# A change to a kernel

A Trainium2 kernel in raw Bass. Each change is traced through the code before it is run; then its result is given, and at the end why.

## The inputs

The reference program's inputs, by name, type and shape:

~~~text
x: float32 [16, 256, 256]
cond_512: float32 [16, 128]
L0_cond_k_aff_w: float32 [256, 128]
L0_cond_k_aff_b: float32 [256]
L0_cond_k_w: float32 [256, 256]
L0_cond_k_b: float32 [256]
L0_cond_o_aff_w: float32 [256, 128]
L0_cond_o_aff_b: float32 [256]
L0_cond_o_w: float32 [256, 256]
L0_cond_o_b: float32 [256]
L1_cond_weight: float32 [256, 256]
L1_cond_bias: float32 [256]
L1_cond_affine_w: float32 [256, 128]
L1_cond_affine_b: float32 [256]
L2_cond_down_project: float32 [256, 64]
L2_cond_down_gamma: float32 [128, 64]
L2_cond_down_beta: float32 [128, 64]
L2_cond_up_project: float32 [64, 256]
L2_cond_up_gamma: float32 [128, 256]
L2_cond_up_beta: float32 [128, 256]
L3_cond_W_dec: float32 [128, 7710]
L3_cond_b_dec: float32 [7710]
L3_cond_V: float32 [30, 256]
~~~

## The kernel

This version passes the check below. Parts that the changes do not touch are left out, as marked.

~~~python
from collections import namedtuple
from contextlib import ExitStack
import concourse.bass as bass
from concourse import mybir
ALU = mybir.AluOpType
ACT = mybir.ActivationFunctionType
AX_X = mybir.AxisListType.X
F32 = mybir.dt.float32
BF16 = mybir.dt.bfloat16
P = 128
LAYERS = 3
NEG = -1e30
EPS = 1e-8
CLAMP = 256.0
LEFT_PARTS = "hhhmml"
RIGHT_PARTS = "lmhhmh"
Step = namedtuple("Step", "i par uses")
def following(s):
    return Step(s.i + 1, 1 - s.par, s.uses + s.par)
def preceding(s):
    return Step(s.i - 1, 1 - s.par, s.uses - (1 - s.par))
def wait(eng, sem, count):
    if isinstance(count, int) and count <= 0:
        return
    eng.wait_ge(sem, count)
def held(eng, *values):
    return [v if isinstance(v, int) else eng.snap(v) for v in values]
def cond_resid_kernel(nc, x, cond, ka_w, ka_b, k_w, k_b, oa_w, oa_b, o_w, o_b, w1, b1, la_w, la_b,
                      down, dgamma, dbeta, up, ugamma, ubeta, w_dec, b_dec, v_mat, out):
    B, N, F = x.shape
    S = cond.shape[1]
    H = 16
    D = F // H
    KC = F // P
    RANK = v_mat.shape[0]
    HID = down.shape[1]
    NB = 2
    T = NB * N
    STEPS = B // NB
    Q = T // P
    CH = 4
    XT = 8
    G = T // XT
    GC = G // CH
    GAIN = 1.0 / float(S) ** 0.5
    PLACED = len(LEFT_PARTS) + len(RIGHT_PARTS)
    NDEC = w_dec.shape[1]
    UCH = 16
# ... lines 49 to 51 left out
    rows_dram = nc.dram_tensor("rows_dram", (B, 2 * HID + 2 * F), F32, kind="Internal").ap()
    u_dram = nc.dram_tensor("u_dram", (B, UCH * 512), F32, kind="Internal").ap()
    keys_dram = nc.dram_tensor("keys_dram", (2, 4, H, 2, D, G), F32, kind="Internal").ap()
    with ExitStack() as ctx:
        def sb(name, shape, dt=F32):
            return ctx.enter_context(nc.sbuf_tensor(name, shape, dt))
        def sem(name):
            return ctx.enter_context(nc.semaphore(name))
# ... lines 60 to 62 left out
        table_c = sb("table_c", [P, STEPS, 17])
        cur_a = sb("cur_a", [P, 8])
        cur_c = sb("cur_c", [P, 2, 17])
# ... lines 66 to 68 left out
        v_pad = sb("v_pad", [P, NB, F])
        u_all = sb("u_all", [P, B, KC, RANK])
        biases = sb("biases", [P, 9, KC])
# ... lines 72 to 82 left out
        rest = sb("rest", [P, KC, T])
# ... lines 84 to 95 left out
        x1 = sb("x1", [P, KC, T])
        x2 = sb("x2", [P, KC, T])
        x3 = sb("x3", [P, KC, T])
        act2 = sb("act2", [P, N])
        y3 = sb("y3", [P, N])
        out_sb = sb("out_sb", [P, Q, F])
        w_mod = [sb(f"w_mod{n}", [P, NB, KC, F]) for n in range(LAYERS)]
# ... lines 103 to 105 left out
        w_down = sb("w_down", [P, NB, KC, HID])
        w_up_pad = sb("w_up_pad", [P, NB, F])
        u_pad = sb("u_pad", [P, NB, KC, HID])
# ... lines 109 to 112 left out
        raw_c = raw[:, 3840:3968]
        aff_t = z[:, :, :, :].rearrange("p a g c -> p (a g c)")[:, 0:768].rearrange("p (l f) -> p l f", l=LAYERS)
        gb = x3[:, :, :].rearrange("p k t -> p (k t)")
        gamma_beta = gb[:, 0:640]
        row_sb = z_t[:, :, :, :].rearrange("p a g c -> p (a g c)")[:, 0:640]
        o_w_perm = y[:, :, :].rearrange("p k t -> p (k t)")[:, 0:512].rearrange("p (o c i) -> p o c i", o=KC, c=KC)
        w_dec_sb = gram[:, 1].rearrange("p a h t -> p (a h t)").bitcast(F32)[:, 0:NDEC]
        u_sb = o_rows[:, :, :, :].rearrange("p h x g -> p (h x g)").rearrange("p (k n) -> p k n", n=512)
        psum = ctx.enter_context(nc.psum_tensor("psum", [P, 8, 512], F32))
        SC, OB, PA, PC = 0, 2, 4, 6
        pa = psum[:, PA:PA + 2, :]
        pc = psum[:, PC:PC + 2, :]
        ld_k = sem("ld_k")
        ld_w = sem("ld_w")
        ld_g = sem("ld_g")
        ld_wdec = sem("ld_wdec")
        ld_pads = sem("ld_pads")
        ld_bias_k = sem("ld_bias_k")
        ld_bias = sem("ld_bias")
        ld_x = [sem(f"ld_x{p}") for p in range(2)]
        st_rows = sem("st_rows")
        st_u = sem("st_u")
        ld_u = sem("ld_u")
        ld_gate = sem("ld_gate")
        st_keys = [sem(f"st_keys{p}") for p in range(2)]
# ... lines 138 to 170 left out
        keys_ev = sem("keys_ev")
# ... lines 172 to 187 left out
        cur_c_set = sem("cur_c_set")
# ... lines 189 to 199 left out
        c3_mm = sem("c3_mm")
        act_done = sem("act_done")
        c4_mm = sem("c4_mm")
        x3_done = sem("x3_done")
        c5_mm = sem("c5_mm")
        y3_done = sem("y3_done")
        c6_mm = sem("c6_mm")
        x4_done = sem("x4_done")
        c7_mm = sem("c7_mm")
        out_ev = sem("out_ev")
        W_BANK = (2, 3, 2)
        SUM_BANK = (7, 1)
        DEM = (slice(0, 2 * B), slice(2 * B, 6 * B))
        block = ctx.enter_context(nc.Block())
        def perm(ap):
            return ap.rearrange("p (a c d) -> p c d a", a=H // 2, c=KC)
        def steps(eng, body):
            body(Step(0, 0, 0), "XPSB")
            body(Step(1, 1, 0), "XKPSBC")
            with eng.Fori(0, (STEPS - 4) // 2) as m:
                body(Step(2 * m + 2, 0, m + 1), "XKPSBC")
                body(Step(2 * m + 3, 1, m + 1), "XKPSBC")
            body(Step(STEPS - 2, 0, STEPS // 2 - 1), "KPSBC")
            body(Step(STEPS - 1, 1, STEPS // 2 - 1), "BC")
            body(Step(STEPS, 0, STEPS // 2), "C")
        @block.sync
        def _(sp):
            def load(dst, src, s):
                sp.dma_start(dst, src).then_inc(s, 16)
            def load_biases(which, s):
                with nc.allow_non_contiguous_dma(reason="bias columns"):
                    for n, v, permuted in which:
                        order = "(a c d) -> d a c" if permuted else "(c p) -> p c"
                        sizes = {"a": H // 2, "c": KC} if permuted else {"c": KC}
                        load(biases[:, n, :], v.rearrange(order, **sizes), s)
            def decoder_out():
                sp.wait_ge(su_u_ev, 4)
                for c in range(4):
                    dst = u_dram.rearrange("b (k c n) -> c b k n", c=4, n=512)[c]
                    if c < 3:
                        sp.dma_start(dst, u_sb[32 * c:32 * c + B, :, :]).then_inc(st_u, 16)
                    else:
                        sp.dma_start(dst[:, 0:3, :], u_sb[96:96 + B, 0:3, :]).then_inc(st_u, 16)
                        last = NDEC - (UCH - 1) * 512
                        sp.dma_start(dst[:, 3, 0:last], u_sb[96:96 + B, 3, 0:last]).then_inc(st_u, 16)
            def decoder_in():
                sp.wait_ge(st_u, 16 * 5)
                with nc.allow_non_contiguous_dma(reason="bias columns"):
                    for c in range(KC):
                        src = u_dram[:, c * P * RANK:(c + 1) * P * RANK].rearrange("b (p k) -> p b k", k=RANK)
                        sp.dma_start(u_all[:, :, c, :], src).then_inc(ld_u, 16)
                    for b in range(NB):
                        src = u_dram.rearrange("(s b) n -> b n s", b=NB)[b][F * RANK:(F + 1) * RANK, :]
                        sp.dma_start(ybias[64 * b:64 * b + RANK, :], src).then_inc(ld_u, 16)
            def gates(s):
                used, first = held(sp, 2 * s.i, NB * s.i)
                rows = rows_dram[bass.ds(first, NB), :]
                wait(sp, gate_mul, used)
                sp.dma_start(down_row[:, :, :, :].rearrange("p b a h -> p b (a h)"),
                             rows[:, 0:2 * HID].unsqueeze(0).to_broadcast([P, NB, 2 * HID])).then_inc(ld_gate, 16)
                gamma, beta = rows[:, 2 * HID:2 * HID + F], rows[:, 2 * HID + F:2 * HID + 2 * F]
                sp.dma_start(up_row[:, :], gamma.unsqueeze(1).to_broadcast([NB, HID, F])).then_inc(ld_gate, 16)
                for b in range(NB):
                    sp.dma_start(beta_pad[HID * b:HID * (b + 1), b, :], beta[b:b + 1, :].to_broadcast([HID, F]))\
                        .then_inc(ld_gate, 16)
            def mask_rows(par):
                for side in range(2):
                    sp.dma_start(gram[96:98, par, side],
                                 mask[96:98, side, :].unsqueeze(1).to_broadcast([2, H, T]))\
                        .then_inc(ld_mask[par], 16)
            def spread(a):
                evacuated, read, split, stored = held(sp, 4 * (a.i + 1), CH * (a.i - 1), a.i + 1, 64 * (a.uses + 1))
                sp.wait_ge(keys_ev, evacuated)
                def store_keys(q):
                    sp.dma_start(keys_dram[a.par, q].rearrange("j t d g -> d (j t) g"),
                                 keys[:, :, :].rearrange("p b (t q g) -> p (b t) q g", t=2, q=4)[:, :, q, :])\
                        .then_inc(st_keys[a.par], 16)
                start = isinstance(a.i, int) and a.i == 0
                if not start:
# ... lines 279 to 301 left out
            def load_x(a):
                first, used = held(sp, a.i * T, 2 * (a.i - 1))
                rows = x_rows[bass.ds(first, T), :].rearrange("(q p) f -> p q f", p=P)
                wait(sp, xt_mm, used)
                sp.dma_start(x_in[:, a.par], rows).then_inc(ld_x[a.par], 16)
            def body(s, stages):
                if "X" in stages:
                    load_x(following(following(s)))
                if "P" in stages:
                    spread(following(s))
                if isinstance(s.i, int) and s.i == 0:
                    decoder_in()
                if "B" in stages:
                    sp.wait_ge(o_ev, CH * (s.i + 1))
                    for t in range(CH):
                        sp.dma_start(o_t[:, :, t].rearrange("p k x g -> p k (x g)"),
                                     o_rows[32 * t:32 * t + D].rearrange("p h x g -> p h (x g)")).then_inc(ld_o, 16)
                    gates(s)
                if "C" in stages:
                    c = preceding(s)
                    first, ready = held(sp, c.i * T, 2 * (c.i + 1))
                    rows = out_rows[bass.ds(first, T), :].rearrange("(q p) f -> p q f", p=P)
                    sp.wait_ge(out_ev, ready)
                    sp.dma_start(rows, out_sb[:, :, :]).then_inc(st_out, 16)
# ... lines 326 to 348 left out
            steps(sp, body)
            sp.wait_ge(st_out, 16 * STEPS)
        @block.gpsimd
        def _(pool):
# ... lines 353 to 356 left out
            pool.memset(cond_t[:, :], 0.0).then_inc(pads_done, 1)
            pool.memset(v_pad[:, :, :], 0.0).then_inc(pads_done, 1)
            pool.memset(b_dec_c[:, :], 0.0).then_inc(pads_done, 1)
            pool.memset(ybias[:, :], 0.0).then_inc(pads_done, 1)
            pool.memset(u_pad[:, :, :, :], 0.0).then_inc(pads_done, 1)
            pool.memset(beta_pad[:, :, :], 0.0).then_inc(pads_done, 1)
            pool.memset(up_pad[:, :, :], 0.0).then_inc(pads_done, 1)
# ... lines 364 to 371 left out
            with nc.allow_non_contiguous_dma(reason="bias columns"):
                pool.wait_ge(pads_done, 7)
                for b in range(NB):
                    pool.dma_start(up_pad[HID * b:HID * (b + 1), b, :], up).then_inc(ld_pads, 16)
                    pool.dma_start(v_pad[64 * b:64 * b + RANK, b, :], v_mat).then_inc(ld_pads, 16)
                    pool.dma_start(b_dec_c[64 * b:64 * b + RANK, :],
                                   b_dec[F * RANK:(F + 1) * RANK].rearrange("(k o) -> k o", o=1))\
# ... lines 379 to 382 left out
            def normalise(s, n):
                pool.wait_ge(inv_done, CH * s.i + n + 1)
                pool.wait_ge(exp_done, CH * s.i + n + 1)
                b = n % 2
                pool.tensor_tensor(z[:, b], z[:, b], row_inv[:, b, :].unsqueeze(2).to_broadcast([P, GC, 32]),
                                   ALU.mult).then_inc(norm_done, 1)
            def residue(a):
                pool.wait_ge(h_done, a.i + 1)
                wait(pool, l_done, a.i)
                pool.tensor_tensor(rest[:, :, :], keys[:, :, :], part["h"][:, :, :], ALU.subtract)\
                    .then_inc(r1_done, 1)
            def modulate(n, c, col, done):
                styles = cur_c[:, c.par, col:col + 4].rearrange("p (k b) -> p b k", b=NB)
                pool.tensor_tensor(w_mod[n][:, :, :, :], w_t[:, n].unsqueeze(1).to_broadcast([P, NB, KC, F]),
                                   styles.unsqueeze(3).to_broadcast([P, NB, KC, F]), ALU.mult).then_inc(done, 1)
            def modulate_low_rank(c):
                pool.wait_ge(ld_gate, 64 * (c.i + 1))
                wait(pool, c4_mm, 2 * c.i)
                for b in range(NB):
                    gam = down_row[:, b, 0, :].unsqueeze(1).to_broadcast([P, KC, HID])
                    pool.tensor_tensor(w_down[:, b], down_sb[:, :, :], gam, ALU.mult).then_inc(gate_mul_p, 1)
                pool.tensor_tensor(w_up_pad[:, :, :], up_pad[:, :, :],
                                   up_row[:, :].unsqueeze(1).to_broadcast([P, NB, F]), ALU.mult)\
# ... lines 406 to 413 left out
            def body(s, stages):
                c = preceding(s)
                if "B" in stages:
                    normalise(s, 0)
                    normalise(s, 1)
                if "P" in stages:
                    residue(following(s))
                if "C" in stages:
                    modulate_low_rank(c)
                if "B" in stages:
                    normalise(s, 2)
                    normalise(s, 3)
                if "B" in stages:
                    pool.wait_ge(cur_c_set, s.i + 1)
                    wait(pool, c1_mm, 2 * s.i)
                    modulate(1, s, 0, wo_done)
                    wait(pool, c2_mm, 2 * s.i)
                    modulate(2, s, 8, w1_done)
                if isinstance(s.i, int) and s.i == 0:
                    pool.wait_ge(ld_u, 64)
                    pool.wait_ge(ld_pads, 16 * 8)
                    pool.tensor_tensor(table_c[:, :, 16], ybias[:, :], b_dec_c[:, :].to_broadcast([P, STEPS]),
                                       ALU.add).then_inc(su_uadd, 1)
                    pool.tensor_tensor(u_all[:, :, :, :], u_all[:, :, :, :],
                                       b_dec_t[:, :, :].rearrange("p c k -> p (c k)").unsqueeze(1)
                                       .to_broadcast([P, B, KC * RANK]).rearrange("p b (c k) -> p b c k", c=KC),
                                       ALU.add).then_inc(su_uadd, 1)
            pool.wait_ge(mask_done, 2)
            residue(Step(0, 0, 0))
# ... lines 443 to 446 left out
        def _(act):
            def weights(n):
                act.wait_ge(su_t, (2, 4, 5)[n])
                src = psum[:, W_BANK[n], :]
                act.activation(w_t[:, n].rearrange("p k f -> p (k f)"), src, ACT.Copy).then_inc(su_ev, 1)
                act.activation(w_sq[:, n].rearrange("p k f -> p (k f)"), src, ACT.Square).then_inc(su_sq, 1)
            def square_roots(n):
                act.wait_ge(su_var, n + 1)
                t = DEM[n]
                act.activation(eps_t[:, t], eps_t[:, t], ACT.Sqrt).then_inc(su_sqrt, 1)
            def x_evacuate(a):
                act.wait_ge(xt_mm, 2 * (a.i + 1))
                wait(act, k_mm, 2 * a.i)
                wait(act, res_done, 2 * a.i)
                act.activation(x_t[:, :, :], pa, ACT.Copy).then_inc(xt_ev, 1)
            def keys_evacuate(a):
                if isinstance(a.i, int) and a.i == 0:
                    act.wait_ge(ld_bias_k, 16 * 2)
                else:
                    before = preceding(a)
                    act.wait_ge(st_keys[before.par], 64 * (before.uses + 1))
                    act.wait_ge(r1_done, a.i)
                    act.wait_ge(h_done, a.i)
                act.wait_ge(cur_a_set, a.i + 1)
                for c in range(KC):
                    act.wait_ge(k_mm, 2 * a.i + c + 1)
                    for b in range(NB):
                        t = slice(N * b, N * (b + 1))
                        act.activation(keys[:, c, t], pa[:, c, t], ACT.Identity, bias=biases[:, 3, c:c + 1],
                                       scale=cur_a[:, 4 + 2 * c + b:5 + 2 * c + b]).then_inc(keys_ev, 1)
            def exponent(s, n):
                act.wait_ge(z_done, CH * s.i + n + 1)
                b = n % 2
                act.activation(z[:, b], z[:, b], ACT.Exp, scale=D ** -0.5).then_inc(exp_done, 1)
            def spread_diagonal(s, n):
                act.wait_ge(zt_done, CH * s.i + n + 1)
                wait(act, av_mm, CH * s.i + n - 1)
                if isinstance(s.i, int) and s.i == 0 and n == 0:
                    act.wait_ge(diag_zero, 1)
                b = n % 2
                for q in range(4):
                    r = slice(32 * q, 32 * q + 32)
                    act.activation(diag[r, b, :, r], z_t[r, b], ACT.Copy).then_inc(diag_done, 1)
            def evacuate_l1(c, o):
                act.wait_ge(c2_mm, 2 * c.i + o + 1)
                for b in range(NB):
                    t = slice(N * b, N * (b + 1))
                    k = 12 + 2 * o + b
                    act.activation(y[:, o, t], pc[:, o, t], ACT.Identity, bias=biases[:, 5, o:o + 1],
                                   scale=cur_c[:, c.par, k:k + 1]).then_inc(c2_ev, 1)
            def body(s, stages):
                c = preceding(s)
                if "B" in stages:
                    exponent(s, 1)
                if "K" in stages:
                    keys_evacuate(following(s))
                if "B" in stages:
                    spread_diagonal(s, 0)
                    spread_diagonal(s, 1)
                    exponent(s, 2)
                if "C" in stages:
                    act.wait_ge(cur_c_set, c.i + 1)
                    wait(act, x2_done, 2 * c.i)
                    evacuate_l1(c, 0)
                if "B" in stages:
                    exponent(s, 3)
                if "C" in stages:
                    evacuate_l1(c, 1)
                if "B" in stages:
                    spread_diagonal(s, 2)
                if "C" in stages:
                    act.wait_ge(c3_mm, c.i + 1)
                    wait(act, c4_mm, 2 * c.i)
                    act.activation(act2[:, :], pc[:, 0, 0:N], ACT.Relu).then_inc(act_done, 1)
                if "B" in stages:
                    spread_diagonal(s, 3)
                if "X" in stages:
                    x_evacuate(following(following(s)))
                if "C" in stages:
                    act.wait_ge(c5_mm, c.i + 1)
                    wait(act, c6_mm, 2 * c.i)
                    act.activation(y3[:, :], pc[:, 0, 0:N], ACT.Identity, bias=cur_c[:, c.par, 16:17])\
                        .then_inc(y3_done, 1)
                if "S" in stages:
                    exponent(following(s), 0)
                if "C" in stages:
                    wait(act, st_out, 16 * c.i)
                    for o in range(2):
                        act.wait_ge(c7_mm, 2 * c.i + o + 1)
                        act.activation(out_sb[:, 2 * o:2 * o + 2, :].rearrange("p q f -> p (q f)"), pc[:, o, :],
                                       ACT.Copy).then_inc(out_ev, 1)
            weights(0)
            x_evacuate(Step(0, 0, 0))
            square_roots(0)
            keys_evacuate(Step(0, 0, 0))
            x_evacuate(Step(1, 1, 0))
            weights(1)
            weights(2)
            act.wait_ge(su_rows, 1)
            act.activation(row_sb[0:32, 0:2 * HID], psum[0:32, 3, 0:2 * HID], ACT.Copy).then_inc(su_rows_ev, 1)
            act.activation(row_sb[0:32, 2 * HID:640], psum[0:32, 0, :], ACT.Copy).then_inc(su_rows_ev, 1)
            square_roots(1)
# ... lines 549 to 552 left out
        def _(dve):
            def by_step(ap):
                return ap.rearrange("p c (s b) -> p c s b", b=NB)
            def columns(table, at):
                return table[:, :, at:at + 4].rearrange("p s (c b) -> p c s b", b=NB)
            def styles(n, layers):
                k = slice(2 * layers.start, 2 * layers.stop)
                dve.wait_ge(su_style, n + 1)
                cols = psum[:, SUM_BANK[n], k.start * B:k.stop * B].rearrange("p (k b) -> p k b", b=B)
                dve.tensor_tensor(style[:, k, :], cols, biases[:, layers, :].rearrange("p l c -> p (l c)")
                                  .unsqueeze(2).to_broadcast([P, k.stop - k.start, B]), ALU.add).then_inc(su_st, 1)
                dve.wait_ge(su_st, 3 * n + 1)
                dve.tensor_tensor(style2[:, k, :], style[:, k, :], style[:, k, :], ALU.mult).then_inc(su_st, 1)
            def demodulations(n):
                t = DEM[n]
                dve.wait_ge(su_dem, n + 1)
                dve.tensor_scalar(eps_t[:, t], psum[:, SUM_BANK[n], 96 + t.start:96 + t.stop], EPS, None, ALU.add)\
                    .then_inc(su_var, 1)
                dve.wait_ge(su_sqrt, n + 1)
                dem = style2[:, :, :].rearrange("p k b -> p (k b)")
                dve.reciprocal(dem[:, t], eps_t[:, t]).then_inc(su_st, 1)
                dve.wait_ge(su_st, 3 * n + 3)
            def prepare_a(a):
                wait(dve, keys_ev, 4 * a.i)
                dve.tensor_copy(cur_a[:, :], table_a[:, a.i, :]).then_inc(cur_a_set, 1)
                dve.wait_ge(cur_a_set, a.i + 1)
                wait(dve, k_mm, 2 * a.i)
                for b in range(NB):
                    for c in range(KC):
                        dve.tensor_scalar(w_mod[0][:, b, c, :], w_t[:, 0, c, :],
                                          cur_a[:, 2 * c + b:2 * c + b + 1], None, ALU.mult).then_inc(wk_done, 1)
            def keep_x(a):
                dve.wait_ge(xt_ev, a.i + 1)
                for c in range(KC):
                    dve.tensor_scalar(x_res[:, a.par, c, :], x_t[:, c, :], biases[:, 4, c:c + 1], None, ALU.add)\
                        .then_inc(res_done, 1)
            def split_high(a):
                dve.wait_ge(keys_ev, 4 * (a.i + 1))
                if not (isinstance(a.i, int) and a.i == 0):
                    before = preceding(a)
                    dve.wait_ge(ld_gram[before.par], 16 * PLACED * (before.uses + 1))
                dve.tensor_copy(part["h"][:, :, :], keys[:, :, :]).then_inc(h_done, 1)
            def split_middle(a):
                dve.wait_ge(r1_done, a.i + 1)
                dve.tensor_copy(part["m"][:, :, :], rest[:, :, :]).then_inc(m_done, 1)
            def split_low(a):
                dve.wait_ge(m_done, a.i + 1)
                dve.tensor_tensor(part["l"][:, :, :], rest[:, :, :], part["m"][:, :, :], ALU.subtract)\
                    .then_inc(l_done, 1)
            def shift(s, n):
                k = CH * s.i + n
                b = n % 2
                dve.wait_ge(g_mm, k + 1)
                scores = psum[:, SC + b, :].rearrange("p (g j) -> p g j", j=32)
                dve.tensor_reduce(row_max[:, b, :], scores, AX_X, ALU.max).then_inc(max_done, 1)
                dve.wait_ge(max_done, k + 1)
                wait(dve, zt_done, k - 1)
                dve.tensor_tensor(z[:, b], scores, row_max[:, b, :].unsqueeze(2).to_broadcast([P, GC, 32]),
                                  ALU.subtract).then_inc(z_done, 1)
            def row_sums(s, n):
                k = CH * s.i + n
                b = n % 2
                dve.wait_ge(exp_done, k + 1)
                dve.tensor_reduce(row_sum[:, b, :], z[:, b], AX_X, ALU.add).then_inc(sum_done, 1)
                dve.wait_ge(sum_done, k + 1)
                wait(dve, norm_done, k - 1)
                dve.reciprocal(row_inv[:, b, :], row_sum[:, b, :]).then_inc(inv_done, 1)
            def transpose(s, n):
                k = CH * s.i + n
                b = n % 2
                dve.wait_ge(norm_done, k + 1)
                wait(dve, diag_done, 4 * (k - 1))
                dve.transpose(z_t[:, b].rearrange("p g j -> p (g j)"), z[:, b].rearrange("p g j -> p (g j)"))\
                    .then_inc(zt_done, 1)
            def o_evacuate(s, n):
                k = CH * s.i + n
                dve.wait_ge(av_mm, k + 1)
                if n == 0:
                    wait(dve, ld_o, 64 * s.i)
                    if isinstance(s.i, int) and s.i == 0:
                        dve.wait_ge(st_u, 16 * 5)
                src = psum[:, OB + n % 2, :].rearrange("p (r q h) -> p r q h", r=4, q=4)
                dst = o_rows[:, :, :, n * 4:n * 4 + 4].rearrange("p h (t q) r -> p r q (h t)", t=2)
                dve.tensor_copy(dst, src).then_inc(o_ev, 1)
            def add_l0(c, o):
                dve.wait_ge(c1_mm, 2 * c.i + o + 1)
                for b in range(NB):
                    t = slice(N * b, N * (b + 1))
                    k = 4 + 2 * o + b
                    last = dve.scalar_tensor_tensor(x1[:, o, t], pc[:, o, t], cur_c[:, c.par, k:k + 1],
                                                    x_res[:, c.par, o, t], ALU.mult, ALU.add)
                last.then_inc(x1_done, 1)
            def add_l1(c, o):
                dve.wait_ge(c2_ev, 4 * c.i + 2 * o + 2)
                dve.tensor_scalar(y[:, o, :], y[:, o, :], -CLAMP, CLAMP, ALU.max, ALU.min).then_inc(clip_done, 1)
                dve.wait_ge(clip_done, 2 * c.i + o + 1)
                dve.tensor_tensor(x2[:, o, :], y[:, o, :], x1[:, o, :], ALU.add).then_inc(x2_done, 1)
            def body(s, stages):
                c = preceding(s)
                a = following(s)
                if "B" in stages:
                    transpose(s, 0)
                    row_sums(s, 1)
                if "P" in stages:
                    split_high(a)
                if "C" in stages:
                    dve.wait_ge(cur_c_set, c.i + 1)
                    dve.wait_ge(res_done, 2 * (c.i + 1))
                    wait(dve, x2_done, 2 * c.i)
                    add_l0(c, 0)
                if "B" in stages:
                    transpose(s, 1)
                if "C" in stages:
# ... lines 666 to 675 left out
                    row_sums(s, 3)
                    transpose(s, 2)
                if "C" in stages:
                    add_l1(c, 1)
                if "B" in stages:
                    o_evacuate(s, 0)
                    transpose(s, 3)
                if "P" in stages:
                    split_low(a)
                if "B" in stages:
                    o_evacuate(s, 1)
                    o_evacuate(s, 2)
                if "C" in stages:
                    wait(dve, c7_mm, 2 * c.i)
                    for o in range(KC):
                        dve.wait_ge(c4_mm, 2 * c.i + o + 1)
                        dve.scalar_tensor_tensor(x3[:, o, :], x2[:, o, :], 2.0, pc[:, o, :], ALU.mult, ALU.add)\
                            .then_inc(x3_done, 1)
                if "B" in stages:
                    wait(dve, y3_done, s.i - 1)
                    dve.tensor_copy(cur_c[:, s.par, 0:16], table_c[:, s.i, 0:16]).then_inc(cur_c_set, 1)
                if "P" in stages:
                    keep_x(a)
                if "X" in stages:
                    prepare_a(following(a))
                if "B" in stages:
                    o_evacuate(s, 3)
                    if isinstance(s.i, int) and s.i == 0:
                        dve.wait_ge(su_uadd, 2)
                    wait(dve, c5_mm, s.i)
                    dve.tensor_copy(cur_c[:, s.par, 16:17], table_c[:, s.i, 16:17]).then_inc(u_done, 1)
                    dve.tensor_copy(u_pad[:, :, :, 0:RANK], u_all[:, bass.ds(NB * s.i, NB), :, :])\
                        .then_inc(u_done, 1)
                if "S" in stages:
                    shift(a, 0)
                if "C" in stages:
                    for o in range(KC):
                        dve.wait_ge(c6_mm, 2 * c.i + o + 1)
                        dve.tensor_tensor(x3[:, o, :], pc[:, o, :], x3[:, o, :], ALU.add).then_inc(x4_done, 1)
                if "S" in stages:
                    row_sums(a, 0)
                    shift(a, 1)
            dve.wait_ge(su_t, 1)
            dve.wait_ge(pads_done, 7)
            dve.tensor_copy(aff_t[:, 0, :], psum[:, 0, 0:F]).then_inc(su_aff, 1)
            dve.tensor_copy(cond_t[:, 0:B], psum[:, 1, F:F + B]).then_inc(su_aff, 1)
            dve.wait_ge(ld_bias_k, 16 * 2)
            styles(0, slice(0, 1))
            dve.tensor_copy(columns(table_a, 0), by_step(style[:, 0:2, :])).then_inc(su_tab, 1)
            dve.wait_ge(su_ev, 1)
            dve.wait_ge(su_tab, 1)
            for b in range(NB):
                for c in range(KC):
                    dve.tensor_scalar(w_mod[0][:, b, c, :], w_t[:, 0, c, :],
                                      table_a[:, 0, 2 * c + b:2 * c + b + 1], None, ALU.mult).then_inc(wk_done, 1)
            demodulations(0)
            dve.tensor_copy(columns(table_a, 4), by_step(style2[:, 0:2, :])).then_inc(su_tab, 1)
# ... lines 733 to 745 left out
            dve.tensor_copy(aff_t[:, 1, :].rearrange("p (c d a) -> p c d a", c=KC, d=D), perm(psum[:, 0, F:2 * F]))\
                .then_inc(su_aff, 1)
            dve.tensor_scalar(aff_t[:, 2, :], psum[:, 1, 0:F], GAIN, None, ALU.mult).then_inc(su_aff, 1)
            split_middle(first)
            split_low(first)
            prepare_a(following(first))
            styles(1, slice(1, 3))
            dve.tensor_copy(columns(table_c, 0), by_step(style[:, 2:4, :])).then_inc(su_tab, 1)
            dve.tensor_copy(columns(table_c, 8), by_step(style[:, 4:6, :])).then_inc(su_tab, 1)
            demodulations(1)
            dve.tensor_copy(columns(table_c, 4), by_step(style2[:, 2:4, :])).then_inc(su_tab, 1)
            dve.tensor_copy(columns(table_c, 12), by_step(style2[:, 4:6, :])).then_inc(su_tab, 1)
            dve.wait_ge(su_ev, 3)
            dve.wait_ge(su_sq, 3)
# ... lines 760 to 772 left out
        def _(pe):
            mm = nc.tensor.matmul
            def affine_transposes(n):
                for c in range(KC):
                    k = 2 * n + c
                    last = nc.tensor.transpose(psum[:, k // 4, (k % 4) * P:(k % 4 + 1) * P], raw_a[:, n, c, :],
                                               ident[:, :])
                return last
            def weight_transposes(n):
                for c in range(KC):
                    for o in range(KC):
                        src = raw_w[:, n, o, :]
                        src = o_w_perm[:, o, c, :] if n == 1 else src[:, c * P:(c + 1) * P]
                        k = 2 * c + o
                        last = nc.tensor.transpose(psum[:, W_BANK[n], k * P:(k + 1) * P], src, ident[:, :])
                last.then_inc(su_t, 1)
            def style_products(layers):
                for n in layers:
                    for c in range(KC):
                        k = (2 * n + c) * B
                        last = mm(psum[:, SUM_BANK[layers[0] > 0], k:k + B], aff_t[:, n, c * P:(c + 1) * P], cond_t[:, 0:B],
                                  start=True, stop=True)
                last.then_inc(su_style, 1)
            def square_sums(layers):
                for n in layers:
                    for o in range(KC):
                        k = 96 + (2 * n + o) * B
                        for c in range(KC):
                            last = mm(psum[:, SUM_BANK[layers[0] > 0], k:k + B], w_sq[:, n, c, o * P:(o + 1) * P], style2[:, 2 * n + c, :],
                                      start=(c == 0), stop=(c == KC - 1))
                last.then_inc(su_dem, 1)
            def x_transposes(a):
                pe.wait_ge(ld_x[a.par], 16 * (a.uses + 1))
                wait(pe, keys_ev, 4 * a.i)
                for c in range(KC):
                    for q in range(Q):
                        last = nc.tensor.transpose(pa[:, c, q * P:(q + 1) * P],
                                                   x_in[:, a.par, q, c * P:(c + 1) * P], ident[:, :])
                    last.then_inc(xt_mm, 1)
            def project_keys(a):
                pe.wait_ge(xt_ev, a.i + 1)
                pe.wait_ge(wk_done, 4 * (a.i + 1))
                for o in range(KC):
                    for b in range(NB):
                        for c in range(KC):
                            last = mm(pa[:, o, N * b:N * (b + 1)], w_mod[0][:, b, c, o * P:(o + 1) * P],
                                      x_t[:, c, N * b:N * (b + 1)], start=(c == 0), stop=(c == KC - 1))
                    last.then_inc(k_mm, 1)
            def decoder(half):
                for k in range(UCH // 2 * half, UCH // 2 * (half + 1)):
                    q = k % 4
                    w = min(512, NDEC - 512 * k)
                    mm(psum[32 * q:32 * q + 32, 6 + k // 4 % 2, 0:w], cond_t[:, :], w_dec_sb[:, 512 * k:512 * k + w],
                       start=True, stop=True).then_inc(su_u, 1)
            def scores(s, n):
                if n == 0:
                    pe.wait_ge(ld_gram[s.par], 16 * PLACED * (s.uses + 1))
                if isinstance(s.i, int) and s.i == 0 and n == 0:
                    pe.wait_ge(ld_mask[0], 32)
                wait(pe, z_done, CH * s.i + n - 1)
                left, right = (gram[0:98, s.par, side].rearrange("p h (t m) -> p (h t) m", t=2) for side in range(2))
                for g in range(GC):
                    grp = (g // 4) * GC + n * 4 + g % 4
                    for q in range(4):
                        last = mm(psum[32 * q:32 * q + 32, SC + n % 2, 32 * g:32 * g + 32],
                                  left[:, :, q * G + grp], right[:, :, q * G + grp],
                                  start=True, stop=True)
                last.then_inc(g_mm, 1)
            def values(s, n):
                if n == 0:
                    pe.wait_ge(ld_keys[s.par], 16 * (s.uses + 1))
                    if isinstance(s.i, int) and s.i == 0:
                        pe.wait_ge(su_o0, 1)
                k = CH * s.i + n
                pe.wait_ge(diag_done, 4 * (k + 1))
                wait(pe, o_ev, k - 1)
                for r in range(4):
                    for c in range(4):
                        last = mm(psum[32 * c:32 * c + D, OB + n % 2, P * r:P * (r + 1)],
                                  keys_v[:, s.par, :, c * GC + n * 4 + r], diag[:, n % 2, c * 4 + r, :],
                                  start=True, stop=True)
                last.then_inc(av_mm, 1)
            def project_o(c):
                pe.wait_ge(ld_o, 64 * (c.i + 1))
                pe.wait_ge(wo_done, c.i + 1)
                wait(pe, out_ev, 2 * c.i)
                for o in range(KC):
                    for b in range(NB):
                        for k in range(KC):
                            src = o_t[:, k, :, 4 * b:4 * b + 4, :].rearrange("p c x g -> p x c g")
                            last = mm(pc[:, o, N * b:N * (b + 1)], w_mod[1][:, b, k, o * P:(o + 1) * P], src,
                                      start=(k == 0), stop=(k == KC - 1))
                    last.then_inc(c1_mm, 1)
            def layer1(c):
                pe.wait_ge(x1_done, 2 * (c.i + 1))
                pe.wait_ge(w1_done, c.i + 1)
                for o in range(KC):
                    for b in range(NB):
                        for k in range(KC):
                            last = mm(pc[:, o, N * b:N * (b + 1)], w_mod[2][:, b, k, o * P:(o + 1) * P],
                                      x1[:, k, N * b:N * (b + 1)], start=(k == 0), stop=(k == KC - 1))
                    last.then_inc(c2_mm, 1)
            def low_rank_in(w, src, done):
                for k in range(KC):
                    for b in range(NB):
                        last = mm(pc[64 * b:64 * b + 64, 0, 0:N], w[:, b, k, :], src[:, k, N * b:N * (b + 1)],
                                  start=(k == 0), stop=(k == KC - 1))
                last.then_inc(done, 1)
            def low_rank_out(w, src, done):
                for o in range(KC):
                    for b in range(NB):
                        last = mm(pc[:, o, N * b:N * (b + 1)], w[:, b, o * P:(o + 1) * P], src[:, :],
                                  start=True, stop=True)
                    last.then_inc(done, 1)
            def body(s, stages):
                c, a = preceding(s), following(s)
                attention, rest = "B" in stages, "C" in stages
                if "K" in stages:
                    project_keys(a)
                if rest:
                    project_o(c)
                if attention:
                    scores(s, 2)
                    scores(s, 3)
                if rest:
                    layer1(c)
                if attention:
                    values(s, 0)
                    values(s, 1)
                if "X" in stages:
                    x_transposes(following(a))
                if rest:
                    pe.wait_ge(x2_done, 2 * (c.i + 1))
                    pe.wait_ge(gate_mul, 2 * (c.i + 1))
                    low_rank_in(w_down, x2, c3_mm)
                if attention:
                    values(s, 2)
                if rest:
                    pe.wait_ge(act_done, c.i + 1)
                    low_rank_out(w_up_pad, act2, c4_mm)
                if attention:
                    values(s, 3)
                if rest:
                    pe.wait_ge(x3_done, 2 * (c.i + 1))
                    pe.wait_ge(u_done, 2 * (c.i + 1))
                    low_rank_in(u_pad, x3, c5_mm)
                if isinstance(s.i, int) and s.i == 0:
                    pe.wait_ge(ld_mask[1], 32)
                if "S" in stages:
                    scores(a, 0)
                if rest:
                    pe.wait_ge(y3_done, c.i + 1)
                    low_rank_out(v_pad, y3, c6_mm)
                if "S" in stages:
                    scores(a, 1)
                if rest:
                    pe.wait_ge(x4_done, 2 * (c.i + 1))
                    for o in range(2):
                        for q in range(2 * o, 2 * o + 2):
                            for k in range(KC):
                                at = (q % 2) * F + k * P
                                last = nc.tensor.transpose(pc[:, o, at:at + P], x3[:, k, q * P:(q + 1) * P],
                                                           ident[:, :])
                        last.then_inc(c7_mm, 1)
            first = Step(0, 0, 0)
            pe.wait_ge(ident_1, 1)
            pe.wait_ge(ld_k, 16 * 4)
            affine_transposes(0)
            nc.tensor.transpose(psum[:, 1, F:F + B], raw_c[0:B, :], ident[0:B, 0:B]).then_inc(su_t, 1)
            weight_transposes(0)
            x_transposes(first)
            pe.wait_ge(su_aff, 2)
            style_products((0,))
            pe.wait_ge(su_st, 2)
# ... lines 947 to 978 left out
_INS = ['x', 'cond_512', 'L0_cond_k_aff_w', 'L0_cond_k_aff_b', 'L0_cond_k_w', 'L0_cond_k_b', 'L0_cond_o_aff_w',
# ... lines 980 to 982 left out
_OUTS = [((16, 256, 256), 'float32')]
def kernel(**inputs):
# ... lines 985 to 990 left out
    for name in _INS:
        a = _np.ascontiguousarray(inputs[name])
        arrays[f"in_{name}_dram"] = a
        args.append(nc.dram_tensor(f"in_{name}_dram", a.shape, _mybir.dt.from_np(a.dtype), kind="ExternalInput").ap())
    for i, (shape, dtype) in enumerate(_OUTS):
        dt = _mybir.dt.from_np(_np.dtype(dtype))
        args.append(nc.dram_tensor(f"out_{i}_dram", shape, dt, kind="ExternalOutput").ap())
# ... lines 998 to 1002 left out
~~~

## The check

Each version is built for the chip and then run in the instruction-level simulator with its race detector on. The run must end, and the outputs must be finite and agree with the reference within bounds. A version can fail by a data race, a semaphore race, a deadlock, NaN or inf, wrong values, a read of memory that it has not written, or a refusal by the build. The simulator fills memory that was never written with NaN and refuses most reads of bytes that still belong to an earlier tile. The race detector takes semaphore waits and drains, with what follows from them, as order. Queue order serves between TensorE's matmuls and transposes, except in the row-tile case below; on another engine it does not order a compute instruction's write after an earlier compute instruction's read, whatever the distance. It also counts as data races, when nothing orders them, two engines on one PSUM bank and 32-partition quadrant, reads included; two matmuls from different row tiles of one tiling mode into one bank and quadrant; and two Pool instructions in which different Q7 cores both read or both write the same 16 partitions, the cores being counted from each operand's start partition. A wait on an engine's compute instruction covers its earlier compute instructions. Most reads of SBUF or PSUM bytes last written under another tensor's name are refused, padding included.

## Change 1, to the kernel above

~~~diff
--- before.py
+++ after.py
@@ -122,6 +122,8 @@
         SC, OB, PA, PC = 0, 2, 4, 6
         pa = psum[:, PA:PA + 2, :]
         pc = psum[:, PC:PC + 2, :]
+        def rest_banks(c):
+            return pa if isinstance(c.i, int) and c.i == STEPS - 1 else pc
         ld_k = sem("ld_k")
         ld_w = sem("ld_w")
         ld_g = sem("ld_g")
@@ -492,7 +494,7 @@
                 for b in range(NB):
                     t = slice(N * b, N * (b + 1))
                     k = 12 + 2 * o + b
-                    act.activation(y[:, o, t], pc[:, o, t], ACT.Identity, bias=biases[:, 5, o:o + 1],
+                    act.activation(y[:, o, t], rest_banks(c)[:, o, t], ACT.Identity, bias=biases[:, 5, o:o + 1],
                                    scale=cur_c[:, c.par, k:k + 1]).then_inc(c2_ev, 1)
             def body(s, stages):
                 c = preceding(s)
@@ -517,7 +519,7 @@
                 if "C" in stages:
                     act.wait_ge(c3_mm, c.i + 1)
                     wait(act, c4_mm, 2 * c.i)
-                    act.activation(act2[:, :], pc[:, 0, 0:N], ACT.Relu).then_inc(act_done, 1)
+                    act.activation(act2[:, :], rest_banks(c)[:, 0, 0:N], ACT.Relu).then_inc(act_done, 1)
                 if "B" in stages:
                     spread_diagonal(s, 3)
                 if "X" in stages:
@@ -525,7 +527,7 @@
                 if "C" in stages:
                     act.wait_ge(c5_mm, c.i + 1)
                     wait(act, c6_mm, 2 * c.i)
-                    act.activation(y3[:, :], pc[:, 0, 0:N], ACT.Identity, bias=cur_c[:, c.par, 16:17])\
+                    act.activation(y3[:, :], rest_banks(c)[:, 0, 0:N], ACT.Identity, bias=cur_c[:, c.par, 16:17])\
                         .then_inc(y3_done, 1)
                 if "S" in stages:
                     exponent(following(s), 0)
@@ -533,7 +535,7 @@
                     wait(act, st_out, 16 * c.i)
                     for o in range(2):
                         act.wait_ge(c7_mm, 2 * c.i + o + 1)
-                        act.activation(out_sb[:, 2 * o:2 * o + 2, :].rearrange("p q f -> p (q f)"), pc[:, o, :],
+                        act.activation(out_sb[:, 2 * o:2 * o + 2, :].rearrange("p q f -> p (q f)"), rest_banks(c)[:, o, :],
                                        ACT.Copy).then_inc(out_ev, 1)
             weights(0)
             x_evacuate(Step(0, 0, 0))
@@ -639,7 +641,7 @@
                 for b in range(NB):
                     t = slice(N * b, N * (b + 1))
                     k = 4 + 2 * o + b
-                    last = dve.scalar_tensor_tensor(x1[:, o, t], pc[:, o, t], cur_c[:, c.par, k:k + 1],
+                    last = dve.scalar_tensor_tensor(x1[:, o, t], rest_banks(c)[:, o, t], cur_c[:, c.par, k:k + 1],
                                                     x_res[:, c.par, o, t], ALU.mult, ALU.add)
                 last.then_inc(x1_done, 1)
             def add_l1(c, o):
@@ -689,7 +691,7 @@
                     wait(dve, c7_mm, 2 * c.i)
                     for o in range(KC):
                         dve.wait_ge(c4_mm, 2 * c.i + o + 1)
-                        dve.scalar_tensor_tensor(x3[:, o, :], x2[:, o, :], 2.0, pc[:, o, :], ALU.mult, ALU.add)\
+                        dve.scalar_tensor_tensor(x3[:, o, :], x2[:, o, :], 2.0, rest_banks(c)[:, o, :], ALU.mult, ALU.add)\
                             .then_inc(x3_done, 1)
                 if "B" in stages:
                     wait(dve, y3_done, s.i - 1)
@@ -700,21 +702,22 @@
                     prepare_a(following(a))
                 if "B" in stages:
                     o_evacuate(s, 3)
+                if "S" in stages:
+                    shift(a, 0)
+                if "C" in stages:
+                    for o in range(KC):
+                        dve.wait_ge(c6_mm, 2 * c.i + o + 1)
+                        dve.tensor_tensor(x3[:, o, :], rest_banks(c)[:, o, :], x3[:, o, :], ALU.add).then_inc(x4_done, 1)
+                if "S" in stages:
+                    row_sums(a, 0)
+                    shift(a, 1)
+                if "B" in stages:
                     if isinstance(s.i, int) and s.i == 0:
                         dve.wait_ge(su_uadd, 2)
                     wait(dve, c5_mm, s.i)
                     dve.tensor_copy(cur_c[:, s.par, 16:17], table_c[:, s.i, 16:17]).then_inc(u_done, 1)
                     dve.tensor_copy(u_pad[:, :, :, 0:RANK], u_all[:, bass.ds(NB * s.i, NB), :, :])\
                         .then_inc(u_done, 1)
-                if "S" in stages:
-                    shift(a, 0)
-                if "C" in stages:
-                    for o in range(KC):
-                        dve.wait_ge(c6_mm, 2 * c.i + o + 1)
-                        dve.tensor_tensor(x3[:, o, :], pc[:, o, :], x3[:, o, :], ALU.add).then_inc(x4_done, 1)
-                if "S" in stages:
-                    row_sums(a, 0)
-                    shift(a, 1)
             dve.wait_ge(su_t, 1)
             dve.wait_ge(pads_done, 7)
             dve.tensor_copy(aff_t[:, 0, :], psum[:, 0, 0:F]).then_inc(su_aff, 1)
@@ -855,12 +858,15 @@
             def project_o(c):
                 pe.wait_ge(ld_o, 64 * (c.i + 1))
                 pe.wait_ge(wo_done, c.i + 1)
-                wait(pe, out_ev, 2 * c.i)
+                if isinstance(c.i, int) and c.i == STEPS - 1:
+                    pe.wait_ge(keys_ev, 4 * STEPS)
+                else:
+                    wait(pe, out_ev, 2 * c.i)
                 for o in range(KC):
                     for b in range(NB):
                         for k in range(KC):
                             src = o_t[:, k, :, 4 * b:4 * b + 4, :].rearrange("p c x g -> p x c g")
-                            last = mm(pc[:, o, N * b:N * (b + 1)], w_mod[1][:, b, k, o * P:(o + 1) * P], src,
+                            last = mm(rest_banks(c)[:, o, N * b:N * (b + 1)], w_mod[1][:, b, k, o * P:(o + 1) * P], src,
                                       start=(k == 0), stop=(k == KC - 1))
                     last.then_inc(c1_mm, 1)
             def layer1(c):
@@ -869,19 +875,19 @@
                 for o in range(KC):
                     for b in range(NB):
                         for k in range(KC):
-                            last = mm(pc[:, o, N * b:N * (b + 1)], w_mod[2][:, b, k, o * P:(o + 1) * P],
+                            last = mm(rest_banks(c)[:, o, N * b:N * (b + 1)], w_mod[2][:, b, k, o * P:(o + 1) * P],
                                       x1[:, k, N * b:N * (b + 1)], start=(k == 0), stop=(k == KC - 1))
                     last.then_inc(c2_mm, 1)
-            def low_rank_in(w, src, done):
+            def low_rank_in(c, w, src, done):
                 for k in range(KC):
                     for b in range(NB):
-                        last = mm(pc[64 * b:64 * b + 64, 0, 0:N], w[:, b, k, :], src[:, k, N * b:N * (b + 1)],
+                        last = mm(rest_banks(c)[64 * b:64 * b + 64, 0, 0:N], w[:, b, k, :], src[:, k, N * b:N * (b + 1)],
                                   start=(k == 0), stop=(k == KC - 1))
                 last.then_inc(done, 1)
-            def low_rank_out(w, src, done):
+            def low_rank_out(c, w, src, done):
                 for o in range(KC):
                     for b in range(NB):
-                        last = mm(pc[:, o, N * b:N * (b + 1)], w[:, b, o * P:(o + 1) * P], src[:, :],
+                        last = mm(rest_banks(c)[:, o, N * b:N * (b + 1)], w[:, b, o * P:(o + 1) * P], src[:, :],
                                   start=True, stop=True)
                     last.then_inc(done, 1)
             def body(s, stages):
@@ -889,49 +895,61 @@
                 attention, rest = "B" in stages, "C" in stages
                 if "K" in stages:
                     project_keys(a)
-                if rest:
-                    project_o(c)
-                if attention:
+                ends = isinstance(s.i, int) and s.i == STEPS - 1
+                if ends:
                     scores(s, 2)
                     scores(s, 3)
+                if rest and not (isinstance(s.i, int) and s.i == STEPS):
+                    project_o(c)
+                if attention and not ends:
+                    scores(s, 2)
+                    scores(s, 3)
+                if ends:
+                    values(s, 0)
+                    values(s, 1)
                 if rest:
                     layer1(c)
-                if attention:
+                if attention and not ends:
                     values(s, 0)
                     values(s, 1)
+                if ends:
+                    values(s, 2)
+                    values(s, 3)
                 if "X" in stages:
                     x_transposes(following(a))
                 if rest:
                     pe.wait_ge(x2_done, 2 * (c.i + 1))
                     pe.wait_ge(gate_mul, 2 * (c.i + 1))
-                    low_rank_in(w_down, x2, c3_mm)
-                if attention:
+                    low_rank_in(c, w_down, x2, c3_mm)
+                if attention and not ends:
                     values(s, 2)
                 if rest:
                     pe.wait_ge(act_done, c.i + 1)
-                    low_rank_out(w_up_pad, act2, c4_mm)
-                if attention:
+                    low_rank_out(c, w_up_pad, act2, c4_mm)
+                if attention and not ends:
                     values(s, 3)
                 if rest:
                     pe.wait_ge(x3_done, 2 * (c.i + 1))
                     pe.wait_ge(u_done, 2 * (c.i + 1))
-                    low_rank_in(u_pad, x3, c5_mm)
+                    low_rank_in(c, u_pad, x3, c5_mm)
                 if isinstance(s.i, int) and s.i == 0:
                     pe.wait_ge(ld_mask[1], 32)
                 if "S" in stages:
                     scores(a, 0)
                 if rest:
                     pe.wait_ge(y3_done, c.i + 1)
-                    low_rank_out(v_pad, y3, c6_mm)
+                    low_rank_out(c, v_pad, y3, c6_mm)
                 if "S" in stages:
                     scores(a, 1)
+                if ends:
+                    project_o(s)
                 if rest:
                     pe.wait_ge(x4_done, 2 * (c.i + 1))
                     for o in range(2):
                         for q in range(2 * o, 2 * o + 2):
                             for k in range(KC):
                                 at = (q % 2) * F + k * P
-                                last = nc.tensor.transpose(pc[:, o, at:at + P], x3[:, k, q * P:(q + 1) * P],
+                                last = nc.tensor.transpose(rest_banks(c)[:, o, at:at + P], x3[:, k, q * P:(q + 1) * P],
                                                            ident[:, :])
                         last.then_inc(c7_mm, 1)
             first = Step(0, 0, 0)
~~~

### Trace

1. The hunks in order.
   - `rest_banks(c)` is new: `pa` (banks 4, 5) when `c.i` is the int `STEPS - 1`, else `pc` (banks 6, 7).
   - ACT: `evacuate_l1`, the `act2` Relu, the `y3` evacuation and the `out_sb` copy read `rest_banks(c)`. No wait or position in ACT's `body` changes.
   - DVE: `add_l0`, the `x3` product and the `x3` addition read `rest_banks(c)`. The `cur_c[:, s.par, 16:17]` and `u_pad` copies (`u_done`), with the `su_uadd` and `c5_mm` waits, move behind `shift(a, 0)`, the `x4_done` additions, `row_sums(a, 0)` and `shift(a, 1)`.
   - PE: `project_o` waits `keys_ev` instead of `out_ev` for the last step. `layer1`, `low_rank_in`, `low_rank_out` and the final transposes write `rest_banks(c)`, the two low-rank helpers with a new argument.
   - PE `body`: at `s.i == STEPS - 1` (`ends`), scores 2 and 3 go before `project_o(c)`, values 0 and 1 before `layer1(c)`, values 2 and 3 before `low_rank_in(c, w_down, ...)`, and `project_o(s)` is added. `project_o` is dropped at `s.i == STEPS`.

2. Constants. `B` is 16, `NB` 2, so `STEPS` is 8. `steps` gives bodies 0, 1, then a `Fori` of (8 - 4) // 2 = 2 trips for steps 2 to 5, then 6 ("KPSBC"), 7 ("BC") and 8 ("C"). In body 7, `c.i` is 6; in body 8, `c.i` is 7. Loop bodies have a non-int `i`, so they take `pc`. Only `c.i == 7` takes `pa`, and `project_o(s)` in body 7 and everything in body 8 agree on that. The bank choice is consistent across PE, ACT and DVE.

3. Are banks 4 and 5 free when `project_o(7)` writes them? The printed step users are `x_transposes`, `project_keys`, `x_evacuate` and `keys_evacuate`. The last is step 7's keys, made in body 6 under "K". `keys_evacuate` adds 4 per step to `keys_ev`, so `pe.wait_ge(keys_ev, 4 * STEPS)` = 32 means step 7's last evacuation is done, and earlier ACT instructions with it. Each matmul output stays within one bank and starts with `start=True`. The bank handover closes here.

4. The moved DVE copies. Could the later place lose an order? `u_pad` is read by `low_rank_in(c, u_pad, x3, c5_mm)`, and the copy still follows `wait(dve, c5_mm, s.i)`, so the previous reader has ended. The next reader waits `u_done` at 2 * (c.i + 1), in the following body. For column 16 of `cur_c[:, s.par]`, its last reader is `y3` of step `s.i - 2`; `wait(dve, y3_done, s.i - 1)` comes earlier in the same DVE body. In body 0 there is no "C" stage, so PE's `scores(a, 0)` and `scores(a, 1)` do not depend on `u_done`; the delay is not a cycle there. In a middle body, say 3, the `x4` additions wait `c6_mm` of step 2, which follows from step 2's `u_done`, given in body 2. No cycle.

5. Body 7 on PE, first part. `scores(7, 2)` waits `z_done` 4*7 + 1 = 29, `scores(7, 3)` waits 30. Those are `shift(7, 0)` and `shift(7, 1)`, issued on DVE in body 6 under "S". They can be met. `project_o(6)` then waits `ld_o` 448, `wo_done` 7, `out_ev` 12, all from earlier bodies.

6. `values(7, 0)` and `values(7, 1)` before `layer1(6)`. They wait `diag_done` 4*29 = 116 and 120. On ACT, body 7 begins `exponent(s, 1)`, `spread_diagonal(s, 0)`, `spread_diagonal(s, 1)`, ahead of `evacuate_l1`. `spread_diagonal(7, 1)` needs `transpose(7, 1)` on DVE, after `add_l0(6, 0)`, which waits `c1_mm` 13; `project_o(6)` has been issued earlier on PE. This closes. DVE lines 666 to 675 are left out.

7. `values(7, 2)` before `low_rank_in(6)`. It waits `diag_done` 4*31 = 124, the end of `spread_diagonal(7, 2)`. ACT reaches that after `evacuate_l1(6, 0)`, `exponent(7, 3)` and `evacuate_l1(6, 1)`, whose `c2_mm` counts 13 and 14 come from `layer1(6)`, ahead on PE. Its other wait, `o_ev` 29, is `o_evacuate(7, 0)`, behind `add_l1(6, 1)` on DVE, which needs `c2_ev` from those evacuations. This one can be met.

8. `values(7, 3)` before `low_rank_in(6)`. With k = 4*7 + 3 = 31, `pe.wait_ge(diag_done, 4 * (k + 1))` asks for 128. `spread_diagonal` adds 4 per chunk through `for q in range(4)`, so after `spread_diagonal(7, 2)` the count is 4*31 = 124. The missing four come from `spread_diagonal(s, 3)` in body 7. Where does ACT reach it? The lines are: `spread_diagonal(s, 2)`, then under "C" `act.wait_ge(c3_mm, c.i + 1)`, `wait(act, c4_mm, 2 * c.i)`, the Relu into `act2`, and only then `spread_diagonal(s, 3)`. With `c.i` 6 the wait is `c3_mm` >= 7.

9. Who gives the seventh `c3_mm`? `low_rank_in(c, w_down, x2, c3_mm)` adds 1 per step by `last.then_inc(done, 1)`, and steps 0 to 5 have given 6 when PE enters body 7. The seventh is `low_rank_in` for c = 6, which in body 7 stands behind
   `if ends: values(s, 2); values(s, 3)`.
   So PE waits for `diag_done` 128 before it issues it, while ACT waits for that very increment before it issues the activations that take `diag_done` from 124 to 128.

10. Does any reordering help? ACT is strict FIFO by the Trainium skill's PSUM page, so `spread_diagonal(7, 3)` cannot pass the blocked wait. PE's window pulls only weight loads ahead; its matmuls stay in program order by the TensorE page. In the old order `values(s, 3)` stood after `low_rank_in(w_down, ...)` and `low_rank_out(w_up_pad, ...)`, so the cycle did not exist. In bodies 1 to 6 `ends` is false and that order is kept; the cycle arises in body 7 alone, on every schedule. No other printed line increments `diag_done` or `c3_mm`.

11. The remaining places. `project_o(7)` would wait `ld_o` 512 and `wo_done` 8; the first depends on `o_evacuate(7, 3)` and the second on `cur_c_set` 8 after `x3` of step 6, which also stand behind the blocked point. The calls all pass the new `c` argument, and each single DVE operation still has one PSUM tensor input.

12. Weighing. The bank switch, the `keys_ev` guard and the moved `u_done` copies hold on the printed lines. The certain fault is the two-engine cycle in body 7: PE held at `values(7, 3)` on `diag_done` 128, ACT held at `c3_mm` 7. No earlier race or wrong read was found. The forecast is that the run stops without ending, in the last attention step.

Verdict before the run: it deadlocks (chance of passing: 2 in 100).

### Result

The version deadlocked.

~~~text
DeadlockException: Deadlock detected!
simulate(): machine quiescent with 13 timeline(s) still parked — deadlock:
  Core 0: ACT waits for PE, PE waits for ACT.
  The program has branches, so an instruction said to be still to come may never run.
  Core 0: ACT is stuck at I-1121 (EventSemaphore, just before kernel.py:522): c3_mm (Sem180) is 6 and must be >= 7. PE I-4522 (Matmult, kernel.py:884) would add 1, but comes 21 instructions after I-4500, where PE is stuck; 1 more instruction would add to it.
  Core 0: PE is stuck at I-4500 (EventSemaphore, just before kernel.py:854): diag_done (Sem165) is 124 and must be >= 128. ACT I-1125 (Activation, kernel.py:491) would add 1, but comes 3 instructions after I-1121, where ACT is stuck; 3 more inst
~~~

## Trying a fix

Steps 8 to 10 found it: ACT's `c3_mm` is 6, needing 7, while PE's `diag_done` is 124, needing 128 at `values(7, 3)`; the cut message names that cycle. The repair issues step 6's `low_rank_in` before `values(7, 3)`; only that call moves.

~~~diff
--- before.py
+++ after.py
@@ -915,5 +915,4 @@
                 if ends:
                     values(s, 2)
-                    values(s, 3)
                 if "X" in stages:
                     x_transposes(following(a))
@@ -922,4 +921,6 @@
                     pe.wait_ge(gate_mul, 2 * (c.i + 1))
                     low_rank_in(c, w_down, x2, c3_mm)
+                if ends:
+                    values(s, 3)
                 if attention and not ends:
                     values(s, 2)
~~~

With `c3_mm` 7 issued first, ACT runs the Relu and `spread_diagonal(7, 3)`, bringing `diag_done` to 128. The other wait, `o_ev` 30, follows from values 0 and 1. Then `project_o(7)` gets `ld_o` 512 and `wo_done` 8 without needing the later transposes. Counts stay unchanged. The risk is a race that the deadlock hid in the early projection or the moved `u_done` copies; the printed waits appear to cover both. Chance of passing: 88 in 100.

The patched version passed the check.

The run confirms that moving the one call removes the cycle and that the check finds no second fault behind it. The try also rested on left-out lines: the moved-ahead `low_rank_in` waits for `x2_done` 14 and `gate_mul` 14, and neither the call of `add_l1(c, 0)` nor the increments of `gate_mul` are printed. The pass shows that both counts are reached. It was not run on a chip. The patch cures the fault and gives up only the early place of `values(7, 3)` ahead of step 6's first low-rank product; it still precedes `low_rank_out`. The `u_done` move and the early projection passed together, so neither was tested alone.

## Why change 1 failed

The rule is in the code: each engine's next increment stands behind its own wait, on queues that the Trainium skill's PSUM and TensorE pages keep in order. Before the change, PE issued `low_rank_in(w_down, x2, c3_mm)` ahead of `values(s, 3)`, which protected these lines. A chip would hang too (not run); the Trainium skill's hang page lists an unsatisfiable set of semaphore waits as a cause.

The trace in hindsight. The verdict before the run was right. Steps 8 and 9 decided it, and step 10 rightly excludes reordering. Step 7 ("This one can be met") runs past the left-out DVE lines before `row_sums(s, 3)`; the result settles it, since PE passed `values(7, 2)` and stopped at the wait of `values(7, 3)`. The bank switch and moved `u_done` copies of steps 3 and 4 stay in the patched version, which passed the simulator; on a chip they are not run.

To carry over. When one engine's work is moved ahead, in a peeled step or in any other, recount the semaphore it waits for and read, on the engine that gives the last increments, which wait stands before them; if that wait is met only by work now behind the moved block, the two engines hang.
